# A change to a kernel

A Trainium2 kernel in raw Bass. Each change is traced through the code before it is run; then its result is given, and at the end why.

## The kernel

This version passes the check below. Parts that the changes do not touch are left out, as marked.

~~~python
from contextlib import ExitStack, contextmanager
import numpy as np
import concourse.bass as bass
from concourse import mybir
ALU = mybir.AluOpType
ACT = mybir.ActivationFunctionType
F32 = mybir.dt.float32
U32 = mybir.dt.uint32
BF16 = mybir.dt.bfloat16
AX_X = mybir.AxisListType.X
P = 128
BANK = 512
B, T, D = 2, 512, 256
NTOK = B * T
NT = NTOK // P
KD = D // P
HT = BANK // P
LN_EPS = 1e-5
HQ, HKV, HD = 16, 4, 16
REP = HQ // HKV
SLOT = 32
# ... lines 22 to 27 left out
NCH = T // C
# ... lines 29 to 133 left out
def moe_zero(nc, m, tag, clsT, bias, gateT, upT, downT, iota_in):
    with ExitStack() as ctx:
        sb = lambda name, shape, dt=F32: ctx.enter_context(nc.sbuf_tensor(f"{tag}_{name}", shape, dt))
        sem = ctx.enter_context(semaphores(nc, tag))
        ps = ctx.enter_context(nc.psum_tensor(f"{tag}_ps", [P, 8, BANK], F32))
# ... lines 139 to 168 left out
        gate_b, up_b, y_b, r_b = [ps[:, i] for i in (0, 1)], [ps[:, i] for i in (2, 3)], [ps[:, i] for i in (4, 5)], ps[:, 6]
# ... lines 170 to 184 left out
        def _(act):
            ln.scalar(act, y_b)
# ... lines 187 to 194 left out
        def _(pe):
            pe.sem_inc(y_ready, Y_FREE)
            ln.tensor(pe, y_b)
# ... lines 198 to 213 left out
            def down(i, u):
                pe.wait_ge(h_ready, i * UNITS + (u + 1 + H_FREE))
                for p in range(2):
                    pe.wait_ge(acc_done, i * 2 * UNITS + (2 * u + p - 1 + A_FREE))
                    for q in range(2):
                        last = pe.matmul(y_b[p][:, q * D:(q + 1) * D], h[u % 2][:, (2 * p + q) * P:(2 * p + q + 1) * P],
# ... lines 220 to 228 left out
        def _(dve):
# ... lines 230 to 256 left out
            def accumulate(i, u):
                half = u % 2
                dve.wait_ge(acc_done, i * 2 * UNITS + (2 * u + A_FREE))
                for p in range(2):
                    dve.wait_ge(y_ready, i * 2 * UNITS + (2 * u + p + 1 + Y_FREE))
                    for q in range(2):
                        t = half * HT + 2 * p + q
                        last = nc.vector.scalar_tensor_tensor(
                            out=m.x[:, t, :], in0=y_b[p][:, q * D:(q + 1) * D],
# ... lines 266 to 284 left out
    before = (r[:, None] < r[None, :]).astype(np.float32)
# ... lines 286 to 297 left out
def moe_gelu(nc, m, tag, gate, gate_bias, fc1, fc1_b, fc2, fc2_b, alpha, iota_in, route_in, xn_rows, ys_rows):
    with ExitStack() as ctx:
        sb = lambda name, shape, dt=F32: ctx.enter_context(nc.sbuf_tensor(f"{tag}_{name}", shape, dt))
        sem = ctx.enter_context(semaphores(nc, tag))
        ps = ctx.enter_context(nc.psum_tensor(f"{tag}_ps", [P, 8, BANK], F32))
# ... lines 303 to 380 left out
        h_b, y_b, r_b, t_b = [ps[:, i] for i in range(4)], [ps[:, i] for i in (4, 5)], ps[:, 6], ps[:, 7]
# ... lines 382 to 423 left out
        def _(act):
            ln.scalar(act, y_b)
# ... lines 426 to 429 left out
            for i in range(TILES):
# ... lines 431 to 438 left out
                for half in range(2):
                    act.wait_ge(fc1_ready, 2 * i + half + 1)
                    for q in range(HT):
                        f = half * HT + q
# ... lines 443 to 449 left out
        def _(pe):
            ln.tensor(pe, y_b)
# ... lines 452 to 459 left out
            pe.matmul(y_b[0][:, 0:P], picks, route[:, R_ONES:R_ONES + P], start=True, stop=True).then_inc(totals_ready, 1)
            pe.matmul(y_b[1][:, 0:P], route[:, R_BEFORE:R_BEFORE + P], picks, start=True, stop=False)
            pe.wait_ge(totals_copied, 1)
            pe.matmul(y_b[1][:, 0:P], totals[:], route[:, R_GROUP:R_GROUP + P], start=False, stop=True)
            pe.matmul(y_b[1][:, P:P + E1], totals[:], route[:, R_GROUP + P:R_GROUP + P + E1], start=True, stop=True).then_inc(ranks_ready, 1)
            pe.wait_ge(token_ready, 2)
            for j in range(2 * NT):
                if j % 4 == 0:
                    pe.wait_ge(in_slot_ready, j // 4 + 1)
                last = pe.matmul(y_b[0][:, 0:2 * TILES], in_slot[:, j, :], token[:, j].rearrange("p a n -> p (a n)"),
# ... lines 470 to 480 left out
            def first(i):
# ... lines 482 to 484 left out
                else:
                    expert[i] = nc.tensor.value_load(owner[0:1, i - E1:i - E1 + 1], min_val=0, max_val=E1 - 1)
                    of = lambda k, f: w1_now[:, f // HT, k, f % HT * P:(f % HT + 1) * P]
                pe.wait_ge(xT_copied, i + 1)
                for half in range(2):
# ... lines 490 to 493 left out
                    for q in range(HT):
                        f = half * HT + q
# ... lines 496 to 499 left out
            def second(i):
# ... lines 501 to 505 left out
                for f in range(NF):
                    last = pe.matmul(y_b[i % 2][:, 0:D], hT[i % 2][:, f, :], of(f), start=(f == 0), stop=(f == NF - 1))
# ... lines 508 to 510 left out
            for i in range(TILES):
                first(i)
# ... lines 513 to 519 left out
            for g in range(2):
                for t in range(HT):
                    last = pe.transpose(x_b[g][0:E1, t * P:(t + 1) * P], wt[:, g * HT + t, :], m.ident[:])
# ... lines 523 to 531 left out
        def _(dve):
# ... lines 533 to 554 left out
            nc.vector.tensor_copy(totals[:], y_b[0][:, 0:P]).then_inc(totals_copied, 1)
# ... lines 556 to 558 left out
            rank = y_b[1][:, 0:P].rearrange("p (j e) -> p j e", j=2 * NT)
            number = y_b[1][:, P:P + E1]
# ... lines 561 to 595 left out
            chain(nc.vector.tensor_copy(in_tile[:, 0:2, :], y_b[0][:, 0:2 * TILES].rearrange("p (a n) -> p a n", a=2)))
# ... lines 597 to 616 left out
            def copy_w1(i):
                if i == E1:
                    dve.wait_ge(owner_ready, 1)
                    for expert in range(E1):
                        dve.wait_ge(w_loaded[expert], 32)
                e = nc.vector.value_load(owner[0:1, i - E1:i - E1 + 1], min_val=0, max_val=E1 - 1)
                for half in range(2):
                    if i > E1:
                        dve.wait_ge(fc1_ready, 2 * (i - 1) + half + 1)
                    nc.vector.tensor_copy(w1_now[:, half], w1[:, bass.ds(e, 1), :, half * F1 // 2:(half + 1) * F1 // 2]
                                          .rearrange("p a k f -> p (a k) f")).then_inc(w1_copied, 1)
            def copy_y(i):
                dve.wait_ge(y_ready, i + 1)
                if i >= 3:
                    dve.wait_ge(ys_stored[i % 3], 16 * (i // 3))
                nc.vector.tensor_copy(ys[:, i % 3, :], y_b[i % 2][:, 0:D]).then_inc(y_copied, 1)
            copy_x(0)
            copy_x(1)
            for i in range(TILES):
                if i + 2 < TILES:
                    copy_x(i + 2)
                if i >= 1:
                    copy_y(i - 1)
                if E1 <= i + 1 < TILES:
                    copy_w1(i + 1)
            copy_y(TILES - 1)
            for t in range(NT):
                if t % 2 == 0:
                    dve.wait_ge(b2_ready, t // 2 + 1)
                    two = m.x[:, t:t + 2, :].rearrange("p t d -> p (t d)")
                    nc.vector.tensor_tensor(two, two, h_b[t // 2], ALU.add).then_inc(b2_added, 1)
                dve.wait_ge(b2_added, t // 2 + 1)
                dve.wait_ge(ys_back[t], 32)
                for r in range(2):
                    j = r * NT + t
                    chain(nc.vector.scalar_tensor_tensor(out=m.x[:, t, :], in0=gathered[r][:, t, :], scalar=w[:, j:j + 1],
                                                         in1=m.x[:, t, :], op0=ALU.mult, op1=ALU.add))
_CONSTS = {}
def host_constants():
    eye = np.eye(P, dtype=np.float32)
    iota = np.broadcast_to(np.arange(16, dtype=np.float32), (P, 16))
    r = np.arange(P)
    causal = np.where(r[:, None] >= r[None, :], 0.0, -2.0 ** 100).astype(np.float32)
    inv = (np.float32(10000.0) ** (-2.0 * np.arange(HD // 2, dtype=np.float32) / HD)).astype(np.float32)
    theta = np.arange(T, dtype=np.float32)[:, None] * inv[None, :]
    both = (np.cos(theta) + np.sin(theta)).astype(np.float32)
    both = np.concatenate([both, both], axis=1).T
    slot = np.zeros((SLOT, T), np.float32)
    slot[:HD] = both
    slot[HD] = 1.0
    rope = np.tile(slot, (HKV, 1))
    half = r // C
    same = half[:, None] == half[None, :]
    t = r % C
    up = same & (t[:, None] <= t[None, :])
    tri = up.astype(np.float32)
    ones = np.ones((P, P), np.float32)
    last = (same & (t[:, None] == C - 1)).astype(np.float32)
    last0 = np.zeros((P, P), np.float32)
    last0[C - 1] = 1.0
    last1 = np.zeros((P, P), np.float32)
    last1[P - 1] = 1.0
    cap = np.where(up, CLIP, -1e4).astype(np.float32)
    masks = []
    for size in (2 * BASE, 4 * BASE):
        pair = r // size
        low = (r % size) >= size // 2
        off = (pair[:, None] == pair[None, :]) & low[:, None] & ~low[None, :]
        masks.append((off | (eye > 0)).astype(np.float32))
    table = np.concatenate([eye, causal, tri, ones, last, last0, last1], axis=1)
    stacked = lambda full: np.concatenate([full[0:C, 0:C], full[C:P, C:P]], axis=0)
    eye16 = np.tile(np.eye(BASE, dtype=np.float32).reshape(1, BASE * BASE), (P, 1))
    compact = np.concatenate([stacked(a) for a in [eye, cap, tri - eye] + masks], axis=1)
    return {"c_table": np.ascontiguousarray(table), "c_iota": np.ascontiguousarray(iota), "c_rope": np.ascontiguousarray(rope),
            "c_compact": np.ascontiguousarray(compact), "c_eye16": eye16, "c_route": route_constants()}
(C_EYE, C_CAUSAL, C_TRI, C_ONES, C_LAST, C_LAST0, C_LAST1) = range(7)
(H_EYE, H_CAP, H_STRICT, H_LEVEL) = range(4)
def const(table, n):
    return table[:, n * P:(n + 1) * P]
def half_const(table, n):
# ... lines 697 to 708 stand in the diff
        ps = ctx.enter_context(nc.psum_tensor(f"{tag}_ps", [P, 8, BANK], F32))
        qT = sb("qT", [P, REP, NTOK])
        kT = sb("kT", [P, NTOK])
        v = sb("v", [P, NT, HKV, SLOT])
        wo = sb("wo", [P, KD, D])
        bo_b = sb("bo_b", [P, D])
        mask = sb("mask", [P, P], BF16)
        ident = sb("ident", [P, P], BF16)
        with ExitStack() as ctx2:
            sb2 = lambda name, shape, dt=F32: ctx2.enter_context(nc.sbuf_tensor(f"{tag}_{name}", shape, dt))
            sem = ctx2.enter_context(semaphores(nc, tag))
            ln = LayerNorm(nc, sem, m)
            wq_in = sb2("wq_in", [P, KD, D])
            wk_in = sb2("wk_in", [P, KD, HKV * HD])
            wv = sb2("wv", [P, KD, HKV * HD])
            wq = sb2("wq", [P, KD, REP, P])
            wk = sb2("wk", [P, KD, P])
            bias = sb2("bias", [P, REP + 1])
            bv_b = sb2("bv_b", [P, HKV * HD])
            rope = sb2("rope", [P, T])
            rope_q = sb2("rope_q", [P, T])
            mask_in = sb2("mask_in", [P, P])
            cleared, loaded, padded, proj, evac, v_ready, v_done = (sem(n) for n in (
                "cleared", "loaded", "padded", "proj", "evac", "v_ready", "v_done"))
            block = ctx2.enter_context(nc.Block())
            LOADS = 8 + 2 * HKV
            CLEARS = 6
            @block.sync
            def _(sp):
                sp.dma_start(wq_in[:], WqT.rearrange("(k p) n -> p k n", p=P)).then_inc(loaded, 16)
                sp.dma_start(wk_in[:], WkT.rearrange("(k p) n -> p k n", p=P)).then_inc(loaded, 16)
                sp.dma_start(wv[:], WvT.rearrange("(k p) n -> p k n", p=P)).then_inc(loaded, 16)
                sp.dma_start(rope[:], rope_in).then_inc(loaded, 16)
                sp.dma_start(bv_b[:], bv.partition_broadcast(P)).then_inc(loaded, 16)
                sp.dma_start(bo_b[:], bo.partition_broadcast(P)).then_inc(loaded, 16)
                sp.dma_start(mask_in[:], const(table, C_CAUSAL)).then_inc(loaded, 16)
                sp.dma_start(wo[:], WoT.rearrange("(k p) n -> p k n", p=P)).then_inc(loaded, 16)
                sp.wait_ge(cleared, CLEARS)
                with nc.allow_non_contiguous_dma(reason="small biases"):
                    for g in range(HKV):
                        sp.dma_start(bias[g * SLOT:g * SLOT + HD, 0:REP],
                                     bq.rearrange("(g r d) -> g d r", g=HKV, r=REP)[g]).then_inc(loaded, 16)
                        sp.dma_start(bias[g * SLOT:g * SLOT + HD, REP:REP + 1],
                                     bk.rearrange("(g d a) -> g d a", g=HKV, a=1)[g]).then_inc(loaded, 16)
                sp.wait_ge(loaded, 16 * LOADS)
            @block.gpsimd
            def _(pool):
                nc.gpsimd.memset(wq[:], 0.0).then_inc(cleared, 1)
                nc.gpsimd.memset(wk[:], 0.0).then_inc(cleared, 1)
                nc.gpsimd.memset(bias[:, 0:REP], 0.0).then_inc(cleared, 1)
                nc.gpsimd.memset(bias[:, REP:REP + 1], 1.0).then_inc(cleared, 1)
                nc.gpsimd.memset(v[:, :, :, HD + 1:SLOT], 0.0).then_inc(cleared, 1)
                nc.gpsimd.memset(v[:, :, :, HD:HD + 1], 1.0).then_inc(cleared, 1)
                pool.wait_ge(loaded, 16 * LOADS)
                pool.wait_ge(cleared, CLEARS)
                for k in range(KD):
                    for r in range(REP):
                        nc.gpsimd.tensor_copy(wq[:, k, r, :].rearrange("p (g s) -> p g s", g=HKV)[:, :, 0:HD],
                                              wq_in[:, k, :].rearrange("p (g r d) -> p r g d", g=HKV, r=REP)[:, r]).then_inc(padded, 1)
                    nc.gpsimd.tensor_copy(wk[:, k, :].rearrange("p (g s) -> p g s", g=HKV)[:, :, 0:HD],
                                          wk_in[:, k, :].rearrange("p (g d) -> p g d", g=HKV)).then_inc(padded, 1)
                nc.gpsimd.tensor_scalar(rope_q[:], rope[:], float(HD) ** -0.5, None, ALU.mult).then_inc(padded, 1)
                nc.gpsimd.tensor_copy(mask[:], mask_in[:]).then_inc(padded, 1)
                nc.gpsimd.tensor_copy(ident[:], m.ident[:]).then_inc(padded, 1)
            @block.scalar
            def _(act):
                ln.scalar(act, [ps[:, 4], ps[:, 5]])
            @block.tensor
            def _(pe):
                ln.tensor(pe, [ps[:, 4], ps[:, 5]])
                pe.wait_ge(padded, KD * (REP + 1) + 1)
                n = 0
                for r in range(REP + 1):
                    for b in range(B):
                        if n >= 2:
                            pe.wait_ge(evac, n - 1)
                        for k in range(KD):
                            last = pe.matmul(ps[:, n % 2], wq[:, k, r, :] if r < REP else wk[:, k, :],
                                             m.xnT[:, k, b * T:(b + 1) * T], start=(k == 0), stop=(k == KD - 1))
                        last.then_inc(proj, 1)
                        n += 1
                for t in range(NT):
                    for k in range(KD):
                        last = pe.matmul(ps[:, 2, t * HKV * HD:(t + 1) * HKV * HD], m.xnT[:, k, t * P:(t + 1) * P],
                                         wv[:, k, :], start=(k == 0), stop=(k == KD - 1))
                last.then_inc(v_ready, 1)
            @block.vector
            def _(dve):
                ln.vector(dve)
                dve.wait_ge(loaded, 16 * LOADS)
                dve.wait_ge(padded, KD * (REP + 1) + 1)
                n = 0
                for r in range(REP + 1):
                    for b in range(B):
                        dve.wait_ge(proj, n + 1)
                        out = qT[:, r, b * T:(b + 1) * T] if r < REP else kT[:, b * T:(b + 1) * T]
                        nc.vector.scalar_tensor_tensor(out=out, in0=ps[:, n % 2], scalar=bias[:, r:r + 1],
                                                       in1=(rope_q if r < REP else rope)[:], op0=ALU.add,
                                                       op1=ALU.mult).then_inc(evac, 1)
                        n += 1
                dve.wait_ge(v_ready, 1)
                dve.wait_ge(cleared, CLEARS)
                for t in range(NT):
                    nc.vector.tensor_tensor(v[:, t, :, 0:HD], ps[:, 2, t * HKV * HD:(t + 1) * HKV * HD].rearrange("p (g d) -> p g d", g=HKV),
                                            bv_b[:].rearrange("p (g d) -> p g d", g=HKV), ALU.add).then_inc(v_done, 1)
        with ExitStack() as ctx2:
            sb2 = lambda name, shape, dt=F32: ctx2.enter_context(nc.sbuf_tensor(f"{tag}_{name}", shape, dt))
            sem = ctx2.enter_context(semaphores(nc, tag))
            neg_max = [sb2(f"neg_max{s}", [P, HT, HKV, SLOT]) for s in range(2)]
            pT = [sb2(f"pT{s}", [P, 2, T]) for s in range(PT_BUFS)]
            y_sb = [sb2(f"y_sb{s}", [P, T]) for s in range(2)]
            rden = [sb2(f"rden{s}", [P, HT, HKV]) for s in range(2)]
            zeroed, s_ready, max_ready, turned, q_ready, sT_ready, e_ready, p_ready, pv_ready, y_copied, y_turned, rden_ready, y_done = (
                sem(n) for n in ("zeroed", "s_ready", "max_ready", "turned", "q_ready", "sT_ready", "e_ready", "p_ready", "pv_ready",
                                 "y_copied", "y_turned", "rden_ready", "y_done"))
            block = ctx2.enter_context(nc.Block())
            y_b, aux = ps[:, 6], ps[:, 7]
            aux_tiles = aux.rearrange("p (t g s) -> p t g s", t=HT, g=HKV)
            rows_place = lambda n: n if n < AHEAD else 2 * n - AHEAD + 1
            keys_place = lambda n: AHEAD + n + min(n, ITEMS - AHEAD)
            slot = lambda place: ps[:, 2 * (place % 3):2 * (place % 3) + 2]
            def used_by(place):
                if place < AHEAD:
                    return max_ready, place + 1
                if place >= 2 * ITEMS - AHEAD:
                    return e_ready, place - ITEMS + 1
                if (place - AHEAD) % 2:
                    return max_ready, (place - AHEAD + 1) // 2 + AHEAD
                return e_ready, (place - AHEAD) // 2 + 1
            @block.tensor
            def _(pe):
                def slot_free(place):
# ... lines 841 to 847 stand in the diff
                        pe.matmul(slot(rows_place(n))[:, i, 0:(t + 1) * P], qT[rows, r, b * T + t * P:b * T + (t + 1) * P],
                                  kT[rows, b * T:b * T + (t + 1) * P], start=True, stop=False)
                    for i in range(2):
# ... lines 851 to 857 stand in the diff
                    for i in range(2):
                        rows = slice((2 * gp + i) * SLOT, (2 * gp + i + 1) * SLOT)
# ... lines 860 to 887 stand in the diff
                        mm = pe.transpose(aux[:, t * P:(t + 1) * P], y_sb[pair % 2][:, t * P:(t + 1) * P], m.ident[:])
                    mm.then_inc(y_turned, 1)
                for n in range(AHEAD):
                    rows_of_scores(n)
                turn_max(0)
                for n in range(ITEMS + LAG):
                    pair, step = n // (2 * HT), n % (2 * HT)
                    if n < ITEMS:
# ... lines 896 to 907 stand in the diff
                def copy_y(pair):
                    act.wait_ge(pv_ready, 2 * HT * (pair + 1))
                    if pair >= 2:
# ... lines 911 to 923 stand in the diff
            def _(pool):
                for s in range(2):
                    nc.gpsimd.memset(neg_max[s][:], 0.0).then_inc(zeroed, 1)
                for n in range(ITEMS):
                    pool.wait_ge(e_ready, n + 1)
                    diagonal = pT[n % PT_BUFS][:, :, 0:P]
                    nc.gpsimd.affine_select(diagonal, diagonal, [[0, 2], [1, P]], ALU.is_ge, 0.0, base=0,
                                            channel_multiplier=-1).then_inc(p_ready, 1)
# ... lines 932 to 948 stand in the diff
                    y = m.xn[:, b * HT:(b + 1) * HT, :].rearrange("p t (g r d) -> p t g r d", g=HKV, r=REP)[:, :, :, r, :]
                    nc.vector.tensor_tensor(y, aux_tiles[:, :, :, 0:HD], rden[pair % 2][:, :, :, None].broadcast_to([P, HT, HKV, HD]),
                                            ALU.mult).then_inc(y_done, 1)
                dve.wait_ge(zeroed, 2)
                for n in range(AHEAD):
                    maximum(n)
                take_max(0)
                for n in range(ITEMS):
# ... lines 957 to 966 stand in the diff
            sem = ctx2.enter_context(semaphores(nc, tag))
            t_ready, t_copied, o_ready, biased, added = (sem(n) for n in ("t_ready", "t_copied", "o_ready", "biased", "added"))
            block = ctx2.enter_context(nc.Block())
            @block.tensor
            def _(pe):
                def turn(t):
                    if t >= 2:
                        pe.wait_ge(t_copied, t - 1)
                    for k in range(KD):
                        mm = pe.transpose(ps[:, 2 + t % 2, k * P:(k + 1) * P], m.xn[:, t, k * P:(k + 1) * P], m.ident[:])
                    mm.then_inc(t_ready, 1)
                turn(0)
                for t in range(NT):
                    if t + 1 < NT:
                        turn(t + 1)
                    pe.wait_ge(t_copied, t + 1)
                    if t >= 2:
                        pe.wait_ge(added, t - 1)
                    for k in range(KD):
                        mm = pe.matmul(ps[:, t % 2, 0:D], m.xnT[:, k, t * P:(t + 1) * P], wo[:, k, :], start=(k == 0), stop=(k == KD - 1))
                    mm.then_inc(o_ready, 1)
            @block.scalar
            def _(act):
                for t in range(NT):
                    act.wait_ge(t_ready, t + 1)
                    nc.scalar.activation(m.xnT[:, :, t * P:(t + 1) * P],
                                         ps[:, 2 + t % 2, 0:KD * P].rearrange("p (k n) -> p k n", k=KD),
                                         ACT.Copy).then_inc(t_copied, 1)
            @block.vector
            def _(dve):
                nc.vector.tensor_tensor(m.x[:], m.x[:], bo_b[:, None, :].broadcast_to([P, NT, D]), ALU.add).then_inc(biased, 1)
                dve.wait_ge(biased, 1)
                for t in range(NT):
                    dve.wait_ge(o_ready, t + 1)
                    nc.vector.tensor_tensor(m.x[:, t, :], m.x[:, t, :], ps[:, t % 2, 0:D], ALU.add).then_inc(added, 1)
KINDS = 8
(K_BETA, K_NBETA, K_CUM, K_NGE, K_GE, K_KD, K_GL) = range(7)
def delta_gates(nc, m, tag, W_ba, A_log, dt_bias, table, cf, cum_rows):
    with ExitStack() as ctx:
        sb = lambda name, shape, dt=F32: ctx.enter_context(nc.sbuf_tensor(f"{tag}_{name}", shape, dt))
        sem = ctx.enter_context(semaphores(nc, tag))
        ps = ctx.enter_context(nc.psum_tensor(f"{tag}_ps", [P, 8, BANK], F32))
        ln = LayerNorm(nc, sem, m)
        wba = sb("wba", [P, KD, HK * 2 * GRP])
        tri, last, last0, last1 = (sb(n, [P, P]) for n in ("tri", "last", "last0", "last1"))
        neg_a = sb("neg_a", [P, HK])
        dt = sb("dt", [P, HK])
        braw, z, e, u, um1, t1, g = (sb(n, [P, HK, NBC]) for n in ("braw", "z", "e", "u", "um1", "t1", "g"))
        cum_t = sb("cum_t", [P, HK * NBC])
        by_row = sb("by_row", [P, 2, P])
        loaded, ba_ready, az, abs_r, expd, lnd, g_r, cum_r, cum_c, last_r, args, done, chain_sem, rows_r, rows_c, stored = (sem(n) for n in (
            "loaded", "ba_ready", "az", "abs_r", "expd", "lnd", "g_r", "cum_r", "cum_c", "last_r", "args", "done", "chain",
            "rows_r", "rows_c", "stored"))
        block = ctx.enter_context(nc.Block())
        LOADS = 1 + 4 + 2 * GRP
        @block.sync
        def _(sp):
            sp.dma_start(wba[:], W_ba.rearrange("(k p) n -> p k n", p=P)).then_inc(loaded, 16)
            for tile, n in ((tri, C_TRI), (last, C_LAST), (last0, C_LAST0), (last1, C_LAST1)):
                sp.dma_start(tile[:], const(table, n)).then_inc(loaded, 16)
            with nc.allow_non_contiguous_dma(reason="small per-head vectors"):
                for h in range(GRP):
                    for dst, src in ((neg_a, A_log), (dt, dt_bias)):
                        sp.dma_start(dst[h * C:(h + 1) * C, :], src.rearrange("(k h) -> h k", h=GRP)[h].partition_broadcast(C)).then_inc(loaded, 16)
            sp.wait_ge(rows_c, 1)
            for part in range(2):
                heads = slice(part * HK // 2, (part + 1) * HK // 2)
                for h in range(GRP):
                    sp.dma_start(cum_rows[h, heads].rearrange("k n t -> (k n) t"), by_row[:, part, h * C:(h + 1) * C]).then_inc(stored, 16)
            sp.wait_ge(stored, 16 * 2 * GRP)
        @block.tensor
        def _(pe):
            ln.tensor(pe, [ps[:, 4], ps[:, 5]])
            pe.wait_ge(loaded, 16 * LOADS)
            for n in range(NBC):
                c, b = n // B, n % B
                col = (n % 8) * 64
                for h in range(GRP):
                    for k in range(KD):
                        tok = m.xnT[:, k, b * T + c * C:b * T + (c + 1) * C]
# ... lines 1047 to 1135 left out
    PR, TP, GD, _, NM, ONE, several = steps_of(j)
# ... lines 1137 to 1169 left out
    PR, TP, GD, _, NM, ONE, several = steps_of(j + 1)
    SL, BS = several("silu"), several("base")
    PR2, TP2, _, _, _, ONE2, several2 = steps_of(j + 2)
    _, _, _, PO, _, OUT, several0 = steps_of(j - 1)
# ... lines 1174 to 1190 left out
    PR, TP, _, _, _, ONE, several = steps_of(1)
# ... lines 1192 to 1197 left out
    _, _, _, PO, _, OUT, several = steps_of(HK - 1)
# ... lines 1199 to 1202 left out
def delta_net(nc, m, tag, W_qkvz, W_ba, conv_w, A_log, dt_bias, norm_w, W_out, table, compact, eye16_in):
    with ExitStack() as ctx:
# ... lines 1205 to 1211 left out
        ps = ctx.enter_context(nc.psum_tensor(f"{tag}_ps", [P, 8, BANK], F32))
# ... lines 1213 to 1216 left out
        raw = sb("raw", [P, 4, B, CONV - 1 + T])
        cv = sb("cv", [P, 4, B, T])
# ... lines 1219 to 1252 left out
        dve_sems = "cvd sm_r qm_r cf_r row_r X_r C_e base_c base_r mirror_r G_r Zi_r w_r S_r of_r ssq_r ms_r on_r y_done chain".split()
# ... lines 1254 to 1279 left out
        def run(eng, step):
            for t in whole_order():
                step(0, *t)
# ... lines 1283 to 1295 left out
        def _(sp):
# ... lines 1297 to 1313 left out
            def step(i, name, j, *a):
# ... lines 1315 to 1349 left out
            run(sp, step)
        @block.tensor
        def _(pe):
            so_far = {"turn": 0, "gram": 0, "proj": 0, "turn_out": 0, "project_out": 0}
            last_proj = {"A": 0, "C": 0}
            def step(i, name, j, *a):
                kh = head(i, j)
                if name == "proj":
# ... lines 1358 to 1369 left out
                    if u < 4:
                        for k in range(KD):
                            mm = pe.matmul(to, w[:, k, W_COL[u] * P:(W_COL[u] + 1) * P],
                                           m.xnT[:, k, b * T:(b + 1) * T], start=(k == 0), stop=(k == KD - 1))
                    else:
                        for n in range(2 * B):
                            c, b = 2 * (mth - 8) + n // B, n % B
                            for k in range(KD):
                                for h in range(GRP):
                                    mm = pe.matmul(to[half(h), part(n)], m.xnT[:, k, b * T + c * C:b * T + (c + 1) * C],
                                                   w[:, k, W_COL[4 + h] * P:(W_COL[4 + h] + 1) * P], start=(k == 0), stop=(k == KD - 1))
                    mm.then_inc(s_["pj"], 1)
                elif name == "norms":
# ... lines 1383 to 1388 left out
                    if u == b == 0:
                        wait(pe, "qm_r", kh)
                        wait(pe, "oT_r", so_far["turn_out"])
                        wait(pe, "y_done", so_far["project_out"])
# ... lines 1393 to 1496 left out
                elif name == "turn_out":
# ... lines 1498 to 1501 left out
                    wait(pe, "y_done", so_far["project_out"])
# ... lines 1503 to 1506 left out
                elif name == "project_out":
# ... lines 1508 to 1511 left out
                    wait(pe, "y_done", kh * 8 + (2 * n + q))
# ... lines 1513 to 1519 left out
            def counted(i, name, *a):
                step(i, name, *a)
# ... lines 1522 to 1525 left out
        def _(act):
            copy = lambda out, in_, **kw: nc.scalar.activation(out, in_, ACT.Copy, **kw)
            def step(i, name, j, *a):
# ... lines 1529 to 1640 left out
            run(act, step)
        @block.gpsimd
        def _(pool):
            def step(i, name, j, *a):
# ... lines 1645 to 1673 left out
            run(pool, step)
        @block.vector
        def _(dve):
# ... lines 1677 to 1688 left out
            def step(i, name, j, *a):
                kh, f = head(i, j), j % 2
                if name == "tap":
                    u, tap = a
                    g = CONV_COL[u]
                    if tap == 0:
# ... lines 1695 to 1698 left out
                        ins = nc.vector.tensor_scalar(cv[:, u], raw[:, u, :, 0:T], cw[:, g, 0:1], None, ALU.mult)
                    else:
                        chained(i)
                        ins = nc.vector.scalar_tensor_tensor(out=cv[:, u], in0=raw[:, u, :, tap:tap + T], scalar=cw[:, g, tap:tap + 1],
# ... lines 1703 to 1826 left out
                elif name == "project_out":
# ... lines 1828 to 1830 left out
                    nc.vector.tensor_tensor(xs, xs, projected, ALU.add).then_inc(s_["y_done"], 1)
            start_counts(dve, dve_sems)
            dve.wait_ge(const_loaded, 16 * CONSTS)
            run(dve, step)
# ... lines 1835 to 1852 left out
def layouts(i):
# ... lines 1854 to 1866 left out
    for n in "qkvo":
        out[f"W{n}T"] = turned(i[f"L0_attn_W{n}"])
# ... lines 1869 to 1871 left out
def kernel(**inputs):
# ... lines 1873 to 1879 left out
    out = nc.dram_tensor("out_0_dram", (B, T, D), F32, kind="ExternalOutput").ap()
    build(nc, args, out)
    return run_bass_kernel_spmd(nc, [arrays], core_ids=[0]).results[0]["out_0_dram"]
~~~

## The check

Each version is built for the chip and then run in the instruction-level simulator with its race detector on. The run must end, and the outputs must be finite and agree with the reference within bounds. A version can fail by a data race, a semaphore race, a deadlock, NaN or inf, wrong values, a read of memory that it has not written, or a refusal by the build. The simulator fills memory that was never written with NaN and refuses most reads of bytes that still belong to an earlier tile.

## Change 1, to the kernel above

~~~diff
--- before.py
+++ after.py
@@ -697,12 +697,15 @@
     return table[:, n * C:(n + 1) * C]
 HEADS = REP * B
 ITEMS = HEADS * 2 * HT
-AHEAD = 10
-LAG = 2
-PT_BUFS = 4
-def item(n):
-    pair, gp, j = n // (2 * HT), n // HT % 2, n % HT
+AHEAD = 12
+LAG = 4
+PT_BUFS = 6
+def keys_item(n):
+    pair, j, gp = n // (2 * HT), n // 2 % HT, n % 2
     return pair, pair // REP, pair % REP, gp, j
+def rows_item(n):
+    pair, t, gp = n // (2 * HT), (AHEAD // 2 - 1 - n // 2) % HT, 1 - n % 2
+    return pair, pair // REP, pair % REP, gp, t
 def attention(nc, m, tag, WqT, bq, WkT, bk, WvT, bv, WoT, bo, table, rope_in):
     with ExitStack() as ctx:
         sb = lambda name, shape, dt=F32: ctx.enter_context(nc.sbuf_tensor(f"{tag}_{name}", shape, dt))
@@ -841,7 +844,7 @@
                     if place >= 3:
                         pe.wait_ge(*used_by(place - 3))
                 def rows_of_scores(n):
-                    pair, b, r, gp, t = item(n)
+                    pair, b, r, gp, t = rows_item(n)
                     slot_free(rows_place(n))
                     for i in range(2):
                         rows = slice((2 * gp + i) * SLOT, (2 * gp + i + 1) * SLOT)
@@ -851,7 +854,7 @@
                         mm = pe.matmul(slot(rows_place(n))[:, i, t * P:(t + 1) * P], ident[:], mask[:], start=False, stop=True)
                     mm.then_inc(s_ready, 1)
                 def keys_of_scores(n):
-                    pair, b, r, gp, j = item(n)
+                    pair, b, r, gp, j = keys_item(n)
                     slot_free(keys_place(n))
                     if n % (2 * HT) == 0:
                         pe.wait_ge(q_ready, pair + 1)
@@ -860,28 +863,29 @@
                         mm = pe.matmul(slot(keys_place(n))[:, i, 0:T - j * P], kT[rows, b * T + j * P:b * T + (j + 1) * P],
                                        qT[rows, r, b * T + j * P:(b + 1) * T], start=True, stop=True)
                     mm.then_inc(sT_ready, 1)
-                def values(n):
-                    pair, b, r, gp, j = item(n)
-                    pe.wait_ge(p_ready, n + 1)
-                    if n % (2 * HT) == 0 and pair:
+                def values(first):
+                    pair, b, r, _, j = keys_item(first)
+                    pe.wait_ge(p_ready, first + 2)
+                    if first % (2 * HT) == 0 and pair:
                         pe.wait_ge(y_copied, pair)
-                    for i in range(2):
-                        g = 2 * gp + i
-                        mm = pe.matmul(y_b[g * SLOT:(g + 1) * SLOT, j * P:T], v[:, b * HT + j, g, :], pT[n % PT_BUFS][:, i, 0:T - j * P],
-                                       start=(j == 0), stop=(j == HT - 1))
-                    mm.then_inc(pv_ready, 1)
+                    for gp in range(2):
+                        for i in range(2):
+                            g = 2 * gp + i
+                            mm = pe.matmul(y_b[g * SLOT:(g + 1) * SLOT, j * P:T], v[:, b * HT + j, g, :],
+                                           pT[(first + gp) % PT_BUFS][:, i, 0:T - j * P], start=(j == 0), stop=(j == HT - 1))
+                    mm.then_inc(pv_ready, 2)
                 def turn_max(pair):
                     pe.wait_ge(max_ready, 2 * HT * (pair + 1))
                     if pair >= 1:
                         pe.wait_ge(q_ready, pair)
-                    if pair >= 2:
-                        pe.wait_ge(y_done, pair - 1)
+                    if pair >= 3:
+                        pe.wait_ge(y_done, pair - 2)
                     for t in range(HT):
                         mm = pe.transpose(aux[:, t * P:(t + 1) * P], neg_max[pair % 2][:, t].rearrange("p g s -> p (g s)"), m.ident[:])
                     mm.then_inc(turned, 1)
                 def turn_y(pair):
                     pe.wait_ge(y_copied, pair + 1)
-                    pe.wait_ge(q_ready, min(pair + 2, HEADS))
+                    pe.wait_ge(q_ready, min(pair + 3, HEADS))
                     if pair:
                         pe.wait_ge(y_done, pair)
                     for t in range(HT):
@@ -896,12 +900,12 @@
                         keys_of_scores(n)
                     if n + AHEAD < ITEMS:
                         rows_of_scores(n + AHEAD)
-                    if step == 3 and pair:
+                    if n % 2 == 0 and n >= LAG:
+                        values(n - LAG)
+                    if step == 5 and pair + 1 < HEADS:
+                        turn_max(pair + 1)
+                    if step == 7 and 1 <= pair < HEADS:
                         turn_y(pair - 1)
-                    if step == 6 and pair + 1 < HEADS:
-                        turn_max(pair + 1)
-                    if n >= LAG:
-                        values(n - LAG)
                 turn_y(HEADS - 1)
             @block.scalar
             def _(act):
@@ -911,13 +915,13 @@
                         act.wait_ge(y_turned, pair - 1)
                     nc.scalar.activation(y_sb[pair % 2][:], y_b, ACT.Copy).then_inc(y_copied, 1)
                 for n in range(ITEMS):
-                    j = n % HT
+                    j = n // 2 % HT
                     act.wait_ge(sT_ready, n + 1)
                     if n >= PT_BUFS:
-                        act.wait_ge(pv_ready, n + 1 - PT_BUFS)
+                        act.wait_ge(pv_ready, 2 * ((n + 2 - PT_BUFS) // 2))
                     nc.scalar.activation(pT[n % PT_BUFS][:, :, 0:T - j * P], slot(keys_place(n))[:, :, 0:T - j * P],
                                          ACT.Exp).then_inc(e_ready, 1)
-                    if n % (2 * HT) == LAG - 1 and n > LAG:
+                    if n % (2 * HT) == LAG - 2 and n > LAG:
                         copy_y(n // (2 * HT) - 1)
                 copy_y(HEADS - 1)
             @block.gpsimd
@@ -932,17 +936,17 @@
             @block.vector
             def _(dve):
                 def maximum(n):
-                    pair, b, r, gp, t = item(n)
+                    pair, b, r, gp, t = rows_item(n)
                     dve.wait_ge(s_ready, n + 1)
                     nc.vector.tensor_reduce(neg_max[pair % 2][:, t, 2 * gp:2 * gp + 2, HD], slot(rows_place(n))[:, :, 0:(t + 1) * P],
                                             AX_X, ALU.max, negate=True).then_inc(max_ready, 1)
                 def take_max(pair):
-                    pair, b, r, gp, t = item(pair * 2 * HT)
+                    _, b, r, _, _ = keys_item(pair * 2 * HT)
                     dve.wait_ge(turned, pair + 1)
                     q = qT[:, r, b * T:(b + 1) * T]
                     nc.vector.tensor_tensor(q, q, aux, ALU.add).then_inc(q_ready, 1)
                 def normalise(pair):
-                    pair, b, r, gp, t = item(pair * 2 * HT)
+                    _, b, r, _, _ = keys_item(pair * 2 * HT)
                     dve.wait_ge(y_turned, pair + 1)
                     nc.vector.reciprocal(rden[pair % 2][:], aux_tiles[:, :, :, HD]).then_inc(rden_ready, 1)
                     dve.wait_ge(rden_ready, pair + 1)
@@ -957,10 +961,10 @@
                     pair, step = n // (2 * HT), n % (2 * HT)
                     if n + AHEAD < ITEMS:
                         maximum(n + AHEAD)
-                    if step == 3 and pair:
+                    if step == 5 and pair + 1 < HEADS:
+                        take_max(pair + 1)
+                    if step == 7 and pair:
                         normalise(pair - 1)
-                    if step == 6 and pair + 1 < HEADS:
-                        take_max(pair + 1)
                 normalise(HEADS - 1)
         with ExitStack() as ctx2:
             sb2 = lambda name, shape, dt=F32: ctx2.enter_context(nc.sbuf_tensor(f"{tag}_{name}", shape, dt))
~~~

### Trace

1. The hunks in order.
 - Constants: `AHEAD = 12`, `LAG = 4`, `PT_BUFS = 6`. `item` is split into `keys_item` (j outer, gp inner) and `rows_item` (t descending and rotated, gp reversed).
 - `rows_of_scores` and `keys_of_scores` take the new maps.
 - `values(first)` handles two items per call, waits `p_ready` at `first + 2`, and increments `pv_ready` by 2.
 - `turn_max` waits `y_done` from pair 3 on; `turn_y` waits `q_ready` at `min(pair + 3, HEADS)`. Both write `aux`, bank 7.
 - PE loop: values on even n, `turn_max` at step 5, `turn_y` at step 7.
 - Scalar: new j, new `pv_ready` value, `copy_y` at step `LAG - 2`.
 - Vector: `maximum` uses `rows_item`; `take_max` moves to step 5 and `normalise` to step 7.

2. Sizes: HEADS = 4*2 = 8 and ITEMS = 8*2*4 = 64. Do the maps cover everything? `rows_item` for n = 0, 2, 4, 6 gives t = 5%4 = 1, 0, 3, 2; n = 8 gives 1 again. With gp = 1 - n%2, each pair gets all eight (t, gp). `keys_item` gives j = 0,0,1,1,2,2,3,3 with gp 0,1. `maximum` uses the same `rows_item` as the matmuls, and Exp's `j = n // 2 % HT` equals `keys_item`'s j. Widths therefore match: Exp reads and writes `0:T - j * P`, and values reads that same width.

3. Do places agree with `used_by` at AHEAD = 12? Rows 0..11 occupy 0..11, rows 12 place 13, rows 63 place 115. Keys 0 is place 12, keys 51 place 114, keys 52 is 12+52+52 = 116, keys 63 place 127. `used_by(13)` is `max_ready`, 2//2+12 = 13, which is rows 12. `used_by(114)` is `e_ready` 52, keys 51. `used_by(115)` is `max_ready` 104//2+12 = 64. `used_by(116)` is `e_ready` 116-64+1 = 53, keys 52. Every bank pair is guarded by its own reader.

4. Prologue: PE issues rows 0..11, each waiting on the place three earlier. The vector engine runs `maximum(0..11)`, so `turn_max(0)`'s wait for `max_ready` 8 is met; `take_max(0)` waits `turned` 1. Keys 0 waits `max_ready` 10 and `q_ready` 1. All of these arrive.

5. Can `neg_max[pair % 2]` be overwritten before it is transposed? Pair p+2's first item is 8p+16, whose rows are issued at iteration 8p+4. `turn_max(p)` is issued at 8p-3, and the vector engine has passed `dve.wait_ge(turned, pair + 1)` in `take_max(p)` there. For p = 0 both sit in the prologue, with item 16 at iteration 4. The `turned` wait orders this.

6. Is `qT` modified before raw rows are read? `turn_max(p)` waits `max_ready` 8(p+1). At iteration 8p-3 rows through 8p+9 are issued, so the wait is satisfiable, and pair p's rows have all been consumed. Keys of pair p wait `q_ready` at p+1. The row `HD` term is thus added exactly between those two uses.

7. The `aux` order on PE is M0 M1 M2 Y0 M3 Y1 M4 ... M7 Y5 Y6 Y7. M1 and M2 wait `q_ready` 1 and 2. M3 must follow the normalise of Y0: `if pair >= 3` waits `y_done` 1. In general M_p needs p-2 and waits p-2. Y_k follows M_{k+2} and waits `q_ready` k+3, capped at 8. Y6 and Y7 follow Y5 and Y6 and wait `y_done` 6 and 7. The loosened wait on M2 is right, since no Y stands before it.

8. Does the vector engine take them in the same order? It runs take_max(1) at n=5, take_max(2) at 13, normalise(0) at 15, take_max(3) at 21, ..., normalise(6) at 63, then normalise(7). PE has `turn_y(0)` at n=15 and `turn_y(6)` at 63; for n=64..67, steps 0..3 issue neither. `maximum(n + AHEAD)` precedes on the vector queue, and its rows precede on PE in the same iteration. The orders agree, so no cycle arises there.

9. `pT` reuse: Exp n=6 overwrites slot 0 after waiting `pv_ready` 2*(2//2) = 2, from values(0), which read items 0 and 1. n=7 waits 2*(3//2) = 2, same call. n=8 waits 4, from values(2). n=63 waits 2*(59//2) = 58, so values(56) has finished, covering item 57 (57%6 = 3 = 63%6). The Pool edit is finished before values ran, through `p_ready`. All reuse is closed by `pv_ready`.

10. Could the deeper lag deadlock? At iteration n, rows(n+12) waits `e_ready` n, so Exp n-1. With m = n-1, that needs values no later than item m-6, issued by m-2, already past. Values(first) at n = first+4 needs Exp first+1, whose keys are long issued. The tail: keys 55 waits `e_ready` 53, an earlier Exp; values(62) runs at n=66 and waits `p_ready` 64. No cycle appears.

11. `copy_y(0)` is at Exp n=10, waiting `pv_ready` 8, from values(6) at PE iteration 10. PE before that needs `e_ready` 10, i.e. Exp 9, done earlier on the scalar queue. Values(8) at iteration 12 waits `y_copied` 1 before clearing bank 6. Calls at 10, 18, ..., 58 plus the last give eight. For `y_sb`, `copy_y(p)` waits `y_turned` p-1, so Y_{p-2} at iteration 8p-1, before Exp 8p+10. The final wait is `pv_ready` 64 = 32 calls * 2.

12. Does interleaving gp in one bank harm accumulation? The four g write quadrants g*32; the Trainium skill's PSUM page says `first_mm` clears one bank over the written quadrants only, so groups in different quadrants are independent. Each g sees j=0 with start over all 512 columns, then 1, 2, 3. All four have full 128-row contraction, so they are column tiles, which may share a bank.

13. Is one increment on the last of four matmuls sufficient? The skill's TensorE page states that matmuls complete in program order, so yes. The amount 2 is less usual: the skill's overview says compute semaphores step by 1. The printed passing code does `pe.sem_inc(y_ready, Y_FREE)`, but Y_FREE's value and that instruction's class do not settle an engine-attached 2. No line shows a refusal of it; this remains a small doubt.

14. Space: two more `pT` tiles of 2*512*4 = 4096 bytes add 8 KiB per partition. The visible attention tiles in that scope come to about 60 KiB, plus `m`, whose total is left out; the limit is about 208 KiB.

15. Weighing: the riskiest access is `turn_max`'s write of `aux` with the relaxed wait, closed by `pe.wait_ge(y_done, pair - 2)`. The next is six-slot `pT` reuse, closed by the even `pv_ready` thresholds. The only remaining doubt is the increment of 2. The version is forecast to pass.

Verdict before the run: it passes the check (chance of passing: 88 in 100).

### Result

The version passed the check. It also gave the right result on a Trainium2 chip.

## Why change 1 passed

A near version read memory that it had not written, or went out of bounds:

~~~text
RuntimeError: Attempt to read data for sbuf tensor at_pT1 (id: 57) accessed memory that's potentially conflicting with
  - at_rope (line 721, 
~~~

From that version to this one:

~~~diff
--- before.py
+++ after.py
@@ -916,5 +916,5 @@
                     nc.scalar.activation(y_sb[pair % 2][:], y_b, ACT.Copy).then_inc(y_copied, 1)
                 for n in range(ITEMS):
-                    j = n % HT
+                    j = n // 2 % HT
                     act.wait_ge(sT_ready, n + 1)
                     if n >= PT_BUFS:
~~~

The change makes `keys_item` run two gp values for each j, so items 0 and 1 both have j = 0. Three places must agree on that j: the PE write in `keys_of_scores`, the Exp that fills `pT`, and the read in `values`. Exp does not call `keys_item`; it computes its own j, so it is the easiest to miss. The line that keeps it right is `j = n // 2 % HT`. With it, Exp 1 writes `pT[1][:, :, 0:512]`, and `values(0)` reads columns 0:512 of the same tile.

The near version differs only by `j = n % HT`. There Exp 0 still has j = 0, but Exp 1 gets j = 1 and writes columns 0:384. `values(0)` takes its j from `keys_item(0)`, which is 0, and reads `pT[1]` over 0:512. Pool's `affine_select` touches only columns 0:P. In each half, columns 384:512 of `at_pT1` were never written. At least some of those bytes still belong to `at_rope`, a tile of the earlier scope, which matches the message's two names. Likely the reader is that matmul; the visible part of the message does not print the reading instruction. The rule, that most reads of bytes still belonging to an earlier tile are refused, is stated by the check.

The trace in hindsight. The forecast was right. Step 2 decided it: Exp's `j = n // 2 % HT` equals `keys_item`'s j, so the widths that Exp writes and `values` reads match. The last step nevertheless ranked `aux` and slot reuse as the riskiest places and did not name this line.

Step 10 has a small slip: "needs values no later than item m-6". For even m the wait is 2*((m-4)//2) = m-4, which covers item m-5 too. Both items are in the call `values(m-6)`, issued at iteration m-2, so the conclusion stands. Step 4 is loose in saying that each of rows 0..11 waits: `if place >= 3` lets rows 0..2 go without a wait, which is safe since nothing in that loop used their slots before.

The result settles step 13's doubt: `mm.then_inc(pv_ready, 2)` was built, passed the check and gave the right result on the chip. It also settles step 14's space total, which rested on left-out sizes.

To carry over. When a change reorders the items of a loop that several engines run, check every engine that derives the index itself, and compare the width each tile is written with to the width its consumer reads.
